# A change to a kernel

A Trainium2 kernel in raw Bass. Each change is traced through the code before it is run; then its result is given, and at the end why.

## The inputs

From the reference program:

~~~python
kernel_name = 'mk_decoder_preln_d1_seqx_r2_945b1c'
~~~

The reference program's inputs, by name, type and shape:

~~~text
x: float32 [4, 1024, 512]
ctx_1024: float32 [4, 64, 512]
mask_Bx1xSxS2_ik1: int32 [4, 1, 1024, 64]
L0_attn_W_qkv: float32 [512, 1536]
L0_attn_W_out: float32 [512, 512]
L0_attn_b_out: float32 [512]
L0_xattn_Wq: float32 [512, 512]
L0_xattn_bq: float32 [512]
L0_xattn_Wk: float32 [512, 512]
L0_xattn_bk: float32 [512]
L0_xattn_Wv: float32 [512, 512]
L0_xattn_bv: float32 [512]
L0_xattn_Wo: float32 [512, 512]
L0_ffn_w1: float32 [512, 2048]
L0_ffn_b1: float32 [2048]
L0_ffn_w2: float32 [2048, 512]
L0_ffn_b2: float32 [512]
~~~

## The kernel

This version passes the check below. Parts that the changes do not touch are left out, as marked.

~~~python
import concourse.bass as bass
from concourse import mybir
from contextlib import ExitStack
P = 128
BATCH, SEQ, E = 4, 1024, 512
EC = E // P
TILE = 512
NB = TILE // P
TILES = BATCH * SEQ // TILE
TILES_PER_BATCH = SEQ // TILE
KEYS = 64
HEADS, HEAD_DIM = 16, 32
PAIRS = HEADS // 2
HEADS_PER_CHUNK = P // HEAD_DIM
# ... lines 15 to 22 left out
STAGES = 3
# ... lines 24 to 26 left out
SELF_BANK = (4, 3)
# ... lines 28 to 40 stand in the diff
FIRST_BANK = (0, 1, 5, 3)
def decoder_layer_program(nc, x, ctxT, mask, wqkvT, woutT, b_out, xwqT, bq, xwkT, bk, xwvT, bv, xwoT,
# ... lines 43 to 49 left out
    def f(ap):
        return ap.bitcast(fp32)
    def cols(n, width=P):
        return slice(n * width, (n + 1) * width)
# ... lines 54 to 59 left out
    with whole:
        def names(stack):
            def sb(name, shape, dt=fp32):
                return stack.enter_context(nc.sbuf_tensor(name, shape, dt))
            def pair(name, shape):
                return sb(name + "_hi", shape, fp32r), sb(name + "_lo", shape, fp32r)
            def sem(name):
                return stack.enter_context(nc.semaphore(name))
# ... lines 68 to 70 left out
        sb, pair, sem = names(whole)
        bank = [whole.enter_context(nc.psum_tensor(f"bank{i}", [P, TILE], fp32)) for i in range(8)]
# ... lines 73 to 77 left out
        raws = sb("raws", [P, 2 * STAGES, E])
# ... lines 79 to 97 left out
        z1_ready, z2_ready, z3_ready = ln1[4], ln2[4], ln3[4]
        z1T_done, z1T_hi, z1T_lo = sem("z1T_done"), sem("z1T_hi"), sem("z1T_lo")
        z2T_done, z2T_hi, z2T_lo = sem("z2T_done"), sem("z2T_hi"), sem("z2T_lo")
        z3T_done, z3T_hi, z3T_lo = sem("z3T_done"), sem("z3T_hi"), sem("z3T_lo")
        filled = sem("filled")
        b_loaded = sem("b_loaded")
        proj_done, x2_ready = sem("proj_done"), sem("x2_ready")
# ... lines 105 to 124 left out
        def transposed_rows(pe, ready, t, i, to_bank, done):
            pe.wait_ge(ready, NB * t + i + 1)
            for c in range(EC):
                last = pe.transpose(bank[to_bank][:, cols(c)], zn[:, i, cols(c)], ident[:, :])
            last.then_inc(done, 1)
        def transpose_high(act, i, from_bank, done, made, t):
            act.wait_ge(done, NB * t + i + 1)
            act.activation(zT[0][:, :, cols(i)], chunks(bank[from_bank][:, :]), ACT.Copy).then_inc(made, 1)
        def transpose_low(dve, i, from_bank, hi_made, made, t):
            dve.wait_ge(hi_made, NB * t + i + 1)
            dve.tensor_tensor(zT[1][:, :, cols(i)], chunks(bank[from_bank][:, :]), f(zT[0][:, :, cols(i)]),
                              ALU.subtract).then_inc(made, 1)
        def transposed_chunks(pe, t, first_bank):
            pe.wait_ge(z1_ready, NB * (t + 1))
            for c in range(EC):
                for i in range(NB):
                    last = pe.transpose(bank[first_bank + c][:, cols(i)], zn[:, i, cols(c)], ident[:, :])
# ... lines 142 to 165 left out
        def second_residual(dve, b, i, slot, banks=PROJ_BANK):
            dve.wait_ge(proj_done, NB * b + i + 1)
            dve.tensor_tensor(resid[:, slot, i, :], bank[banks[i]][:, :], resid[:, slot, i, :], ALU.add
                              ).then_inc(x2_ready, 1)
# ... lines 170 to 177 left out
        with layer:
            sb, pair, sem = names(layer)
# ... lines 180 to 185 left out
            x_in = sb("x_in", [P, NB, E])
            bout_row = sb("bout_row", [P, E])
# ... lines 188 to 193 stand in the diff
            bq_col, bk_col = bias_cols[:, 0:EC], bias_cols[:, EC:2 * EC]
            ctx2 = tuple(q[:, :, 0:BATCH * KEYS].rearrange("p c (b k) -> p c b k", b=BATCH) for q in qo)
            wk = attn
# ... lines 197 to 251 left out
            with setup:
                sb, pair, sem = names(setup)
                PARTS = 8
# ... lines 255 to 272 left out
                with nc.Block() as block:
                    @block.sync
                    def _(sp):
# ... lines 276 to 291 left out
                    def _(act):
# ... lines 293 to 316 left out
                    def _(dve):
# ... lines 318 to 344 left out
                        for c in range(EC):
# ... lines 346 to 357 stand in the diff
                                           base=0, pattern=[[-1, P]], channel_multiplier=1).then_inc(shaped, 1)
# ... lines 359 to 361 left out
                    def _(pe):
                        def fold(first_chunk, banks, done):
                            for c in range(EC):
# ... lines 365 to 370 left out
                                for m in range(EC):
                                    pe.matmul(bank[banks + m][:, :], part[1][:, n % PARTS, cols(m)],
                                              part[0][:, (n + 1) % PARTS, :], start=False, stop=False)
                                    last = pe.matmul(bank[banks + m][:, :], part[0][:, n % PARTS, cols(m)],
# ... lines 375 to 398 left out
            with both:
                sb, pair, sem = names(both)
                yv = pair("yv", [P, EC, TILE])
                scratch = sb("scratch", [P, NB, E])
                turned2 = scratch[:, :, :].rearrange("p n e -> p (n e)").rearrange(
                    "p (c q i t) -> p (c q) i t", c=EC, q=QUADS, i=NB)
                HALVES = cols(0, P // 2), cols(1, P // 2)
                act_in = scratch[:, 0:3, :]
                keysT = raws[:, NB:NB + 2, :].rearrange("p s (b c k) -> p (s b) c k", b=BATCH // 2, c=EC)
                mask_i = sb("mask_i", [P, TILE], i32)
                mask_f = f(mask_i[:, :])
                keys_now = sb("keys_now", [P, EC, KEYS])
                values_now = sb("values_now", [P, E])
                prob = scratch[:, 3, :].rearrange("p (i k) -> p i k", i=NB)
                probT = pair("probT", [P, TILE])
                nmax, nbias = sb("nmax", [P, NB]), sb("nbias", [P, NB])
                sums, den, rden = sb("sums", [P, NB]), sb("den", [P, NB]), sb("rden", [P, NB])
                mask_loaded, mask_ready = sem("mask_loaded"), sem("mask_ready")
# ... lines 417 to 422 stand in the diff
                    sem("s1_large"), sem("s1_masked"), sem("s1_max"), sem("s1_bias"), sem("s1_exp"), sem("s1_den"),
                    sem("s1_rden"), sem("prob_ready"))
                s2_masked, attn_full, attn_lo = sem("s2_masked"), sem("attn_full"), sem("attn_lo")
                keys_done, keys_out, keys_stored = sem("keys_done"), sem("keys_out"), sem("keys_stored")
                kv_loaded, kv_hi, kv_ready = sem("kv_loaded"), sem("kv_hi"), sem("kv_ready")
                x_biased, x1_ready = sem("x_biased"), sem("x1_ready")
                BLOCKS, SECOND = [], []
                for h in range(HEADS_PER_CHUNK):
                    r = cols(h, HEAD_DIM)
                    own, other, low = (
                        part_[cols(at_rows, HEAD_DIM), :, :].rearrange("p (m o) n -> p m o n", o=2)
                        [:, :, h // 2, cols(h % 2, KEYS)]
                        for part_, at_rows in ((kb_hi, h), (kb_hi, (h + 2) % HEADS_PER_CHUNK), (kb_lo, h)))
                    BLOCKS.append(((own, low), keys_now[r, :, :]))
                    SECOND.append((other, keys_now[r, :, :]))
                for h in range(HEADS_PER_CHUNK):
                    r = cols(h % 2, KEYS)
                    BLOCKS.append((
# ... lines 441 to 446 stand in the diff
                def key_chunk(m):
                    return bank[KEY_BANK[m // 2]][:, cols(m % 2, BATCH * KEYS)]
                def pipeline(engine, step, last_step, peeled=0):
# ... lines 450 to 454 left out
                    for t in range(TILES - peeled, TILES):
                        step(t, t - 1, t % 2)
                    last_step(TILES - 1)
                def first(t):
# ... lines 459 to 466 stand in the diff
                    return not (isinstance(a, int) and a >= TILES - 2)
                with nc.Block() as block:
                    @block.sync
                    def _(sp):
# ... lines 471 to 485 left out
                        for n in range(VALUE_PAIRS):
                            sp.wait_ge(values_added, n + 1)
                            for b in (2 * n, 2 * n + 1):
                                for d in range(2):
                                    sp.dma_start(values_dram[b, cols(d, KEYS), :], values[n][cols(b % 2, KEYS), :]
                                                 ).then_inc(values_stored, 16)
# ... lines 492 to 498 stand in the diff
                                if first(a):
                                    sp.wait_ge(values_stored, 32 * BATCH)
                                move_squares(sp, raws, range(QUADS), z1_moved)
# ... lines 502 to 504 left out
                            if b is not None:
                                sp.wait_ge(s2_masked, PAIRS * (b + 1))
# ... lines 507 to 526 left out
                            if b is not None:
                                store_x2(b, 1 - par)
                        def store_x2(b, slot):
                            for i in range(NB):
                                sp.wait_ge(x2_ready, NB * b + i + 1)
                                sp.dma_start(x2_dram[b * NB + i, :, :], resid[:, slot, i, :]
# ... lines 533 to 543 stand in the diff
                                               ALU.subtract).then_inc(attn_lo, 1)
                        def step(a, b, par):
                            if first(a):
                                norm_rstd(pool, mv1, ve1, rstd1, ln1, 1)
# ... lines 548 to 554 stand in the diff
                                pool.wait_ge(x_loaded[i], 16 * (a + 1))
                                pool.tensor_tensor(x_in[:, i, :], x_in[:, i, :], bout_row[:, :], ALU.add
                                                   ).then_inc(x_biased, 1)
# ... lines 558 to 563 stand in the diff
                                for c in range(EC):
# ... lines 565 to 570 stand in the diff
                            norm_rstd(pool, mv3, ve3, rstd3, ln3, 0)
                            for j in range(PAIRS):
# ... lines 573 to 575 left out
                    def _(act):
                        def y_high(a, m):
                            act.wait_ge(y_done, EC * a + m + 1)
                            act.activation(yv[0][:, m, :], bank[y_bank(a, m)][:, :], ACT.Copy).then_inc(y_hi, 1)
                        def v_high(a, i):
                            act.wait_ge(v_done, NB * a + i + 1)
                            act.activation(yv[0][:, i, :], bank[VALUE_BANK[i]][:, :], ACT.Copy).then_inc(v_hi, 1)
# ... lines 583 to 588 stand in the diff
                            act.activation(act_in[:, j % 3, :], act_in[:, j % 3, :], ACT.Silu
# ... lines 590 to 596 stand in the diff
                            for n, r in enumerate(HALVES):
                                act.activation(qo[n][r, m, :], bank[m][r, :], ACT.Identity,
                                               bias=bq_col[r, m:m + 1]).then_inc(q_hi, 1)
                        def weight_high(w, first_chunk, made):
                            for c in range(EC):
                                n = first_chunk + c
                                act.wait_ge(raw_loaded[n % RAWS], 16 * (n // RAWS + 1))
                                act.activation(w[0][:, c, :], raw(n), ACT.Copy).then_inc(made, 1)
                        def z1_high_now(a):
                            act.wait_ge(z1_moved, MOVES * a)
                            act.wait_ge(v_done, NB * a)
                            for c in range(EC):
                                z1_high(c)
                        def z1_high(c):
                            act.activation(by_blocks(zT[0], c), by_quads(c), ACT.Copy).then_inc(z1T_hi, 1)
                        def step(a, b, par):
# ... lines 613 to 640 left out
                            act.activation(probT[0][:, :], bank[PROB_BANK][:, :], ACT.Copy).then_inc(pT_hi, 1)
                            if b is not None:
                                silu(b, 6)
# ... lines 644 to 651 stand in the diff
                                for m in range(EC):
                                    if m % 2 == 0:
                                        act.wait_ge(keys_done, m // 2 + 1)
                                    act.activation(keysT[:, :, m, :], key_chunk(m).rearrange(
# ... lines 656 to 663 stand in the diff
                                y_high(a + 1, 0)
                                y_high(a + 1, 1)
                                if first(a):
                                    for i in range(NB):
                                        act.wait_ge(z2T_done, i + 1)
                                        act.activation(attn[0][:, :, cols(i)], chunks(bank[FIRST_Z2_BANK[i]][:, :]),
                                                       ACT.Copy).then_inc(z2T_hi, 1)
                                else:
                                    act.wait_ge(z2_moved, MOVES * a)
                                    for c in range(EC):
                                        act.activation(by_blocks(attn[0], c), by_quads(c), ACT.Copy
                                                       ).then_inc(z2T_hi, 1)
                                y_high(a + 1, 2)
# ... lines 677 to 683 stand in the diff
                                q_high(b, m)
# ... lines 685 to 707 left out
                    def _(dve):
# ... lines 709 to 716 left out
                        def queries_low(chunks_):
                            for c in chunks_:
                                dve.wait_ge(wq_hi, c + 1)
                                dve.tensor_tensor(wq[1][:, c, :], raw(WQ_CHUNK + c), f(wq[0][:, c, :]),
                                                  ALU.subtract).then_inc(wq_lo, 1)
                        def add_values():
                            dve.wait_ge(bias_loaded, 64)
                            for b in range(VALUE_PAIRS):
                                dve.wait_ge(values_done, b + 1)
                                dve.tensor_tensor(values[b], bank[b][:, :], bv_row[:, :], ALU.add
# ... lines 727 to 732 stand in the diff
                                dve.scalar_tensor_tensor(qo[n][HALVES[1 - n], m, :], bank[m][r, :],
                                                         bq_col[r, m:m + 1], f(qo[n][r, m, :]), ALU.add,
                                                         ALU.subtract).then_inc(q_lo, 1)
                        def mask_scores(b, j, banks=SCORE_BANK):
                            dve.wait_ge(s2_done, PAIRS * b + j + 1)
                            if j >= 3:
                                dve.wait_ge(attn_lo, PAIRS * b + j - 2)
                            dve.scalar_tensor_tensor(act_in[:, j % 3, :], bank[banks[j]][:, :], CROSS_SCALE,
                                                     mask_f[:, :], ALU.mult, ALU.mult).then_inc(s2_masked, 1)
# ... lines 742 to 748 stand in the diff
                            dve.wait_ge(z1T_hi, EC * a + c + 1)
                            dve.tensor_tensor(by_blocks(zT[1], c), by_quads(c), f(by_blocks(zT[0], c)), ALU.subtract
                                              ).then_inc(z1T_lo, 1)
                        def rows_ahead(n, b):
                            if b is not None and first(b):
                                dve.wait_ge(z2T_done, NB)
# ... lines 755 to 757 left out
                        def turn2(a, b):
                            dve.wait_ge(z2_ready, NB * (a + 1))
                            dve.wait_ge(attn_lo, PAIRS * (b + 1))
# ... lines 761 to 764 left out
                        def z2_low(a, c):
                            dve.wait_ge(z2T_hi, EC * a + c + 1)
                            dve.tensor_tensor(by_blocks(attn[1], c), by_quads(c), f(by_blocks(attn[0], c)), ALU.subtract
                                              ).then_inc(z2T_lo, 1)
                        def turn(a, blocks):
                            if more(a):
                                for i in blocks:
                                    dve.transpose(turned[:, :, i, :], zn[:, i, :].rearrange(
                                        "p (b f) -> p b f", f=SQUARE)).then_inc(z1_turned, 1)
                        def mask_now(b):
                            dve.wait_ge(mask_loaded, 32 * (b + 1))
# ... lines 776 to 782 stand in the diff
                            if b is not None:
                                if more(a):
# ... lines 785 to 859 left out
                            for i in range(NB):
# ... lines 861 to 863 left out
                                dve.tensor_tensor(x1_rows(i, par), bank[BLOCK_BANK[i]][:, :], x_in[:, i, :],
                                                  ALU.add).then_inc(x1_ready, 1)
# ... lines 866 to 868 left out
                            dve.wait_ge(x1_ready, NB * (a + 1))
# ... lines 870 to 876 stand in the diff
                            for i in range(NB):
                                dve.bn_aggr(mv2[:, i, :], stats[:, i, :]).then_inc(ln2[1], 1)
                            if more(a):
# ... lines 880 to 894 left out
                                if first(a):
                                    for i in range(NB):
                                        dve.wait_ge(z2T_hi, i + 1)
                                        dve.tensor_tensor(attn[1][:, :, cols(i)],
                                                          chunks(bank[FIRST_Z2_BANK[i]][:, :]),
                                                          f(attn[0][:, :, cols(i)]), ALU.subtract).then_inc(z2T_lo, 1)
# ... lines 901 to 905 left out
                            else:
# ... lines 907 to 924 stand in the diff
                            mask_scores(b, 0, LAST_SCORE_BANK)
# ... lines 926 to 946 left out
                    def _(pe):
                        def project(to_bank, lhs, rhs, done):
                            for c in range(EC):
                                last = product(pe, bank[to_bank][:, :], lhs(c), rhs(c), c == 0, c == EC - 1)
# ... lines 951 to 962 left out
                        def cross_output(b, m, banks=OUT_BANK):
                            pe.wait_ge(attn_lo, PAIRS * b + 2 * m + 2)
                            for n in range(2):
                                j = 2 * m + n
# ... lines 967 to 972 stand in the diff
                            if c == EC - 1:
                                last.then_inc(proj_done, 1)
                        def query_share(source, m, c):
                            last = product(pe, bank[m][:, :], at(wq, c, cols(m)), at(source, c), c == 0, c == EC - 1)
                            if c == EC - 1:
                                last.then_inc(q_done, 1)
                        def queries(b):
                            if first(b):
                                pe.wait_ge(wq_lo, EC)
                                pe.wait_ge(z2T_lo, NB)
                            for m, c in [(m, 0) for m in range(EC)] + [(m, c) for m in range(EC)
                                                                       for c in range(1, EC)]:
# ... lines 985 to 1000 stand in the diff
                            if b is not None:
                                queries(b)
# ... lines 1003 to 1009 stand in the diff
                            if b is None:
# ... lines 1011 to 1014 left out
                            pe.wait_ge(y_lo, EC * (a + 1))
                            if b is not None:
                                pe.wait_ge(s2_masked, PAIRS * b + 1)
# ... lines 1018 to 1020 left out
                            for i in range(NB):
                                for c in range(EC):
                                    pe.matmul(self_scores(i, slice(None)), yv[0][:, c, cols(i)],
                                              zT_parts[:, :, c, cols(i)], start=c == 0, stop=False)
                                    last = pe.matmul(self_scores(i, 1), yv[1][:, c, cols(i)],
                                                     zT[0][:, c, cols(i)], start=False, stop=c == EC - 1)
                                if i % 2 == 1:
                                    last.then_inc(s1_done, 1)
                            if b is not None:
# ... lines 1030 to 1036 stand in the diff
                                cross_scores(2)
# ... lines 1038 to 1043 left out
                            for i in range(NB):
                                last = pe.transpose(bank[PROB_BANK][:, cols(i)], prob[:, i, :], ident[:, :])
# ... lines 1046 to 1052 stand in the diff
                            pe.wait_ge(pT_lo, a + 1)
                            if b is not None:
                                pe.wait_ge(s2_masked, PAIRS * (b + 1))
                            for i in range(NB):
                                pe.wait_ge(v_lo, NB * a + max(i, 1) + 1)
# ... lines 1058 to 1072 stand in the diff
                                    for c in range(EC):
                                        last = product(pe, key_chunk(m), at(wk, c, cols(m)),
                                                       at(ctx2, c), c == 0, c == EC - 1)
                                    if m % 2 == 1:
                                        last.then_inc(keys_done, 1)
                            if more(a):
                                pe.wait_ge(x1_ready, NB * (a + 1))
                                pe.wait_ge(z1T_lo, EC * (a + 2))
                                for m in range(EC):
                                    y_rows(a + 1, m)
                                    if first(a) and m == 1:
                                        pe.wait_ge(keys_out, EC)
                                        for i in range(NB):
# ... lines 1086 to 1101 stand in the diff
                                transposed_rows(pe, z3_ready, 0, i, FIRST_BANK[i], z3T_done)
# ... lines 1103 to 1109 stand in the diff
                            cross_scores(3, LAST_SCORE_BANK)
                            transposed_rows(pe, z3_ready, 0, 2, FIRST_BANK[2], z3T_done)
# ... lines 1112 to 1129 stand in the diff
        feed = ExitStack()
        with feed:
            sb, pair, sem = names(feed)
# ... lines 1133 to 1152 left out
            with nc.Block() as block:
                @block.sync
                def _(sp):
# ... lines 1156 to 1185 left out
                def _(pool):
# ... lines 1187 to 1216 left out
                def _(act):
# ... lines 1218 to 1237 left out
                def _(dve):
# ... lines 1239 to 1276 left out
                def _(pe):
# ... lines 1278 to 1311 left out
def kernel(x, ctx_1024, mask_Bx1xSxS2_ik1, L0_attn_W_qkv, L0_attn_W_out, L0_attn_b_out, L0_xattn_Wq, L0_xattn_bq,
# ... lines 1313 to 1330 left out
    for name, value in laid_out.items():
        a = np.ascontiguousarray(value)
        arrays[f"in_{name}"] = a
        args.append(nc.dram_tensor(f"in_{name}", a.shape, mybir.dt.from_np(a.dtype), kind="ExternalInput").ap())
    args.append(nc.dram_tensor("out_dram", (BATCH, SEQ, E), mybir.dt.float32, kind="ExternalOutput").ap())
# ... lines 1336 to 1338 left out
~~~

## The check

Each version is built for the chip and then run in the instruction-level simulator with its race detector on. The run must end, and the outputs must be finite and agree with the reference within bounds. A version can fail by a data race, a semaphore race, a deadlock, NaN or inf, wrong values, a read of memory that it has not written, or a refusal by the build. The simulator fills memory that was never written with NaN and refuses most reads of bytes that still belong to an earlier tile.

## Change 1, to the kernel above

~~~diff
--- before.py
+++ after.py
@@ -28,13 +28,14 @@
 PROB_BANK = 0
 KEY_BANK = (7, 5)
 SCORE_BANK = (4, 5, 6, 7, 1, 2, 3, 4)
-OUT_BANK = (7, 5, 1, 0)
+OUT_BANK = (7, 5)
+WIDE_BANK = ((7, 5), (1, 0))
 BLOCK_BANK = (2, 3, 4, 6)
-FIRST_Z2_BANK = (7, 5, 0, 1)
-Y_BANK = (2, 3, 4, 6)
+FIRST_Z2_BANK = (2, 3, 4, 6)
+LAST_Z2_BANK = (7, 5, 1, 0)
+Y_BANK = (0, 1, 7, 5)
 FIRST_Y_BANK = (4, 6, 5, 7)
-PROJ_BANK = (7, 5, 1, 0)
-END_PROJ_BANK = (7, 0, 1, 5)
+PROJ_BANK = (2, 3, 4, 6)
 LAST_SCORE_BANK = (6, 7, 4, 5, 2, 6, 3, 4)
 LAST_OUT_BANK = (7, 6, 4, 6)
 LAST_PROJ_BANK = (0, 1, 2, 7)
@@ -188,6 +189,8 @@
             causal = sb("causal", [P, P])
             kb_hi, kb_lo = pair("kb", [P, PAIRS, P])
             vb = pair("vb", [P, PAIRS, P])
+            vb_wide = sb("vb_wide", [P, NB, P], fp32r)
+            o_rest = raws[:, NB:NB + 2, :]
             qo = pair("qo", [P, EC, TILE])
             attn = pair("attn", [P, 4, TILE])
             bias_cols = sb("bias_cols", [P, LINE])
@@ -346,12 +349,12 @@
                             chunk_low(dve, 0, c, 4)
                     @block.gpsimd
                     def _(pool):
-                        for blocks in (kb_lo[:, 0:EC, :], kb_lo[:, EC:PAIRS, :], *(part_[:, :, :] for part_ in (kb_hi, *vb))):
+                        for blocks in (kb_lo[:, 0:EC, :], kb_lo[:, EC:PAIRS, :], *(part_[:, :, :] for part_ in (kb_hi, *vb, vb_wide))):
                             pool.memset(f(blocks), 0.0).then_inc(filled, 1)
                         pool.memset(ident[:, :], 0.0).then_inc(filled, 1)
                         pool.memset(causal[:, :], 0.0).then_inc(filled, 1)
                         pool.memset(minus_half[:, :], -0.5).then_inc(filled, 1)
-                        pool.wait_ge(filled, 8)
+                        pool.wait_ge(filled, 9)
                         pool.affine_select(out=ident[:, :], in_=ident[:, :], compare_op=ALU.not_equal, fill=1.0,
                                            base=0, pattern=[[-1, P]], channel_multiplier=1).then_inc(shaped, 1)
                         pool.affine_select(out=causal[:, :], in_=causal[:, :], compare_op=ALU.is_ge, fill=MASKED,
@@ -417,6 +420,7 @@
                 y_done, s1_done, v_done, pT_done, pv_done = (
                     sem("y_done"), sem("s1_done"), sem("v_done"), sem("pT_done"), sem("pv_done"))
                 q_done, s2_done, o_done = sem("q_done"), sem("s2_done"), sem("o_done")
+                o_rested, o_summed, o_wide_lo = sem("o_rested"), sem("o_summed"), sem("o_wide_lo")
                 y_hi, v_hi, pT_hi, q_hi, o_hi = sem("y_hi"), sem("v_hi"), sem("pT_hi"), sem("q_hi"), sem("o_hi")
                 y_lo, v_lo, pT_lo, q_lo, o_lo = sem("y_lo"), sem("v_lo"), sem("pT_lo"), sem("q_lo"), sem("o_lo")
                 s1_large, s1_masked, s1_max, s1_bias, s1_exp, s1_den, s1_rden, prob_ready = (
@@ -441,6 +445,19 @@
                         tuple(v[r, :, :].rearrange("p (m o) n -> p m o n", o=2)[:, :, h // 2, cols(h, HEAD_DIM)]
                               for v in vb),
                         values_now[r, :].rearrange("p (m h e) -> p m h e", m=EC, e=HEAD_DIM)[:, :, h, :]))
+                NARROW, WIDE = [], []
+                for h in range(HEADS_PER_CHUNK):
+                    r = cols(h % 2, KEYS)
+                    source = values_now[r, :].rearrange("p (m h e) -> p m h e", m=EC, e=HEAD_DIM)[:, :, h, :]
+                    hi, lo = (v[r, :, :].rearrange("p (m o) n -> p m o n", o=2)[:, :, h // 2, cols(h, HEAD_DIM)]
+                              for v in vb)
+                    NARROW.append((hi[:, 0:2, :], lo[:, 0:2, :], source[:, 0:2, :]))
+                    hi, lo = (vb_wide[r, :, :].rearrange("p (m o) n -> p m o n", o=2)
+                              [:, :, h // 2, cols(at_cols, HEAD_DIM)]
+                              for at_cols in (h, (h + 2) % HEADS_PER_CHUNK))
+                    WIDE.append((hi, lo, source[:, 2:EC, :]))
+                KV_HI = len(SECOND + BLOCKS + WIDE)
+                KV_LO = HEADS_PER_CHUNK + len(NARROW + WIDE)
                 def self_scores(i, part_):
                     return bank[SELF_BANK[i // 2]][:, :].rearrange(
                         "p (i s n) -> p i s n", i=2, s=2)[:, i % 2, part_, :]
@@ -459,8 +476,6 @@
                     return isinstance(t, int) and t == 0
                 def y_bank(a, m):
                     return FIRST_Y_BANK[m] if first(a) else Y_BANK[m]
-                def proj_bank(a):
-                    return PROJ_BANK if more(a) else END_PROJ_BANK
                 def more(a):
                     return not (isinstance(a, int) and a == TILES - 1)
                 def twice_more(a):
@@ -492,7 +507,7 @@
                         sp.dma_start(b2_row[:, :], b2.partition_broadcast(P)).then_inc(b_loaded, 16)
                         def step(a, b, par):
                             if b is not None:
-                                sp.wait_ge(kv_ready, len(BLOCKS) * (b + 1))
+                                sp.wait_ge(kv_ready, KV_LO * (b + 1))
                                 load_kv(b + 1)
                             if more(a):
                                 sp.wait_ge(z1_turned, NB * (a + 1))
@@ -533,11 +548,16 @@
                                              ).then_inc(x2_stored[i], 16)
                         def last_step(b):
                             sp.wait_ge(z2_moved, MOVES * (TILES - 2))
+                            sp.wait_ge(o_wide_lo, 2 * (TILES - 1))
                             for c in range(STAGES):
                                 load_ff_weights(sp, c)
                         pipeline(sp, step, last_step, peeled=2)
                     @block.gpsimd
                     def _(pool):
+                        def wide_low(b, m):
+                            pool.wait_ge(o_hi, EC * b + m + 1)
+                            pool.tensor_tensor(qo[1][:, m, :], o_rest[:, m - 2, :], f(qo[0][:, m, :]), ALU.subtract
+                                               ).then_inc(o_wide_lo, 1)
                         def silu_low(b, j):
                             pool.wait_ge(attn_full, PAIRS * b + j + 1)
                             pool.tensor_tensor(attn[1][:, j % 4, :], act_in[:, j % 3, :], f(attn[0][:, j % 4, :]),
@@ -548,7 +568,7 @@
                             if more(a):
                                 pool.wait_ge(z1_ready, NB * (a + 2))
                                 if b is not None:
-                                    pool.wait_ge(kv_ready, len(BLOCKS) * b + HEADS_PER_CHUNK)
+                                    pool.wait_ge(kv_ready, KV_LO * b + HEADS_PER_CHUNK)
                             else:
                                 pool.wait_ge(z2_ready, NB * a)
                             for i in range(NB):
@@ -558,6 +578,7 @@
                             if b is not None:
                                 for j in range(8):
                                     silu_low(b, j)
+                                wide_low(b, 2)
                             else:
                                 pool.wait_ge(prob_ready, NB)
                                 pool.wait_ge(wo_hi, EC)
@@ -565,6 +586,8 @@
                                     pool.tensor_tensor(wo[1][:, c, :], raw(WO_CHUNK + c), f(wo[0][:, c, :]),
                                                        ALU.subtract).then_inc(wo_lo, 1)
                             norm_rstd(pool, mv2, ve2, rstd2, ln2, a)
+                            if b is not None:
+                                wide_low(b, 3)
                             if twice_more(a):
                                 norm_rstd(pool, mv1, ve1, rstd1, ln1, a + 2)
                         def last_step(b):
@@ -583,6 +606,14 @@
                         def o_high(b, m, banks=OUT_BANK):
                             act.wait_ge(o_done, EC * b + m + 1)
                             act.activation(qo[0][:, m, :], bank[banks[m]][:, :], ACT.Copy).then_inc(o_hi, 1)
+                        def wide_rest(b, m):
+                            act.wait_ge(o_done, EC * b + m + 1)
+                            for n, r in enumerate(HALVES):
+                                act.activation(o_rest[r, m - 2, :], bank[WIDE_BANK[m - 2][n]][HALVES[1 - n], :], ACT.Copy
+                                               ).then_inc(o_rested, 1)
+                        def wide_high(b, m):
+                            act.wait_ge(o_summed, 4 * b + 2 * m - 2)
+                            act.activation(qo[0][:, m, :], o_rest[:, m - 2, :], ACT.Copy).then_inc(o_hi, 1)
                         def silu(b, j):
                             act.wait_ge(s2_masked, PAIRS * b + j + 1)
                             act.activation(attn[0][:, j % 4, :], act_in[:, j % 3, :], ACT.Silu)
@@ -590,7 +621,8 @@
                                            ).then_inc(attn_full, 1)
                         def keys_high(b):
                             act.wait_ge(kv_loaded, 32 * (b + 1))
-                            for hi, source in SECOND + [(hi, source) for (hi, _), source in BLOCKS]:
+                            for hi, source in (SECOND + [(hi, source) for (hi, _), source in BLOCKS]
+                                               + [(hi, source) for hi, _, source in WIDE]):
                                 act.activation(hi, source, ACT.Copy).then_inc(kv_hi, 1)
                         def q_high(b, m):
                             act.wait_ge(q_done, EC * b + m + 1)
@@ -644,8 +676,12 @@
                                 v_high(a, 2)
                                 v_high(a, 3)
                                 silu(b, 7)
-                                o_high(b, 2)
-                                o_high(b, 3)
+                                wide_rest(b, 2)
+                                wide_rest(b, 3)
+                                if more(a):
+                                    z1_high_now(a + 1)
+                                wide_high(b, 2)
+                                wide_high(b, 3)
                             else:
                                 v_high(a, 3)
                                 z1_high_now(a + 1)
@@ -656,8 +692,6 @@
                                         "p (b k) -> p b k", b=BATCH), ACT.Identity, bias=bk_col[:, m:m + 1]
                                         ).then_inc(keys_out, 1)
                             if more(a):
-                                if b is not None:
-                                    z1_high_now(a + 1)
                                 if not first(a):
                                     act.wait_ge(z2_turned, NB * a)
                                     move_squares(act, scratch, range(QUADS // 2, QUADS), z2_moved)
@@ -677,7 +711,7 @@
                                 y_high(a + 1, 3)
                             else:
                                 for i in range(NB):
-                                    transpose_high(act, i, BLOCK_BANK[i], z2T_done, z2T_hi, 1)
+                                    transpose_high(act, i, LAST_Z2_BANK[i], z2T_done, z2T_hi, 1)
                         def last_step(b):
                             keys_high(b)
                             for m in range(3):
@@ -727,6 +761,11 @@
                                                   ).then_inc(values_added, 1)
                         def o_low(b, m, banks=OUT_BANK):
                             low(qo, m, banks[m], o_hi, o_lo, EC * b + m + 1)
+                        def wide_sum(b, m):
+                            for n, r in enumerate(HALVES):
+                                dve.wait_ge(o_rested, 4 * b + 2 * (m - 2) + n + 1)
+                                dve.tensor_tensor(o_rest[r, m - 2, :], bank[WIDE_BANK[m - 2][n]][r, :], o_rest[r, m - 2, :],
+                                                  ALU.add).then_inc(o_summed, 1)
                         def q_low(b, m):
                             for n, r in enumerate(HALVES):
                                 dve.wait_ge(q_hi, 2 * (EC * b + m) + n + 1)
@@ -742,7 +781,7 @@
                         def x1_rows(i, par):
                             return resid[:, par, i, :]
                         def start_step(b):
-                            dve.wait_ge(kv_hi, len(SECOND + BLOCKS) * b + len(SECOND) + HEADS_PER_CHUNK)
+                            dve.wait_ge(kv_hi, KV_HI * b + len(SECOND) + HEADS_PER_CHUNK)
                             for (hi, lo), source in BLOCKS[:HEADS_PER_CHUNK]:
                                 dve.tensor_tensor(lo, source, f(hi), ALU.subtract).then_inc(kv_ready, 1)
                         def z1_low(a, c):
@@ -776,7 +815,11 @@
                             dve.tensor_scalar(mask_f[:, :], mask_i[:, :], 0.0, None, ALU.not_equal
                                               ).then_inc(mask_ready, 1)
                         def values_low(b):
-                            dve.wait_ge(kv_hi, len(SECOND + BLOCKS) * (b + 1))
+                            dve.wait_ge(kv_hi, KV_HI * (b + 1))
+                            for hi, lo, source in NARROW + WIDE:
+                                dve.tensor_tensor(lo, source, f(hi), ALU.subtract).then_inc(kv_ready, 1)
+                        def last_values_low(b):
+                            dve.wait_ge(kv_hi, KV_HI * (b + 1))
                             for (hi, lo), source in BLOCKS[HEADS_PER_CHUNK:]:
                                 dve.tensor_tensor(lo, source, f(hi), ALU.subtract).then_inc(kv_ready, 1)
                         def step(a, b, par):
@@ -870,7 +913,7 @@
                             dve.nop(nofuse=True)
                             for i in range(NB):
                                 if b is not None and i in (1, 2):
-                                    o_low(b, i + 1)
+                                    wide_sum(b, i + 1)
                                 dve.bn_stats(stats[:, i, :], x1_rows(i, par)).then_inc(ln2[0], 1)
                             dve.wait_ge(ln2[0], NB * (a + 1))
                             dve.nop(nofuse=True)
@@ -907,18 +950,18 @@
                                 next_stats(dve, TILES, (0, 1))
                                 norm_rows(dve, lambda i: x1_rows(i, par), mv2, rstd2, ln2, a)
                                 for i in range(3):
-                                    second_residual(dve, b, i, 1 - par, END_PROJ_BANK)
+                                    second_residual(dve, b, i, 1 - par)
                                 for i in range(NB):
-                                    transpose_low(dve, i, BLOCK_BANK[i], z2T_hi, z2T_lo, a)
+                                    transpose_low(dve, i, LAST_Z2_BANK[i], z2T_hi, z2T_lo, a)
                                 next_stats(dve, TILES, (2, 3))
-                                second_residual(dve, b, 3, 1 - par, END_PROJ_BANK)
+                                second_residual(dve, b, 3, 1 - par)
                         def last_step(b):
                             aggregate(dve, TILES, mv3, ln3)
                             start_step(b)
                             dve.wait_ge(z2T_done, 2 * NB)
                             norm_rows(dve, lambda i: x_in[:, i, :], mv3, rstd3, ln3, 0)
                             q_low(b, 0)
-                            values_low(b)
+                            last_values_low(b)
                             q_low(b, 1)
                             mask_now(b)
                             dve.wait_ge(mask_ready, b + 1)
@@ -967,6 +1010,15 @@
                                 last = product(pe, bank[banks[m]][:, :], at(vb, j), at(attn, j % 4),
                                                n == 0, n == 1)
                             last.then_inc(o_done, 1)
+                        def wide_output(b, m):
+                            pe.wait_ge(attn_lo, PAIRS * b + 2 * m + 2)
+                            for n in range(2):
+                                j = 2 * m + n
+                                to = bank[WIDE_BANK[m - 2][n]][:, :]
+                                pe.matmul(to, vb_wide[:, j - NB, :], attn[1][:, j % 4, :], start=True, stop=False)
+                                last = pe.matmul(to, vb_wide[:, j - NB, :], attn[0][:, j % 4, :],
+                                                 start=False, stop=True)
+                            last.then_inc(o_done, 1)
                         def output_share(i, c, banks):
                             last = product(pe, bank[banks[i]][:, :], at(qo, c, cols(i)), at(wo, c),
                                            c == 0, c == EC - 1)
@@ -985,16 +1037,16 @@
                                 if m == 0 and not first(b):
                                     pe.wait_ge(z2T_lo, EC * b + c + 1)
                                 if c == 0:
-                                    if m >= 2:
-                                        pe.wait_ge(y_lo, EC * (b + 1) + m - 1)
+                                    if m < 2:
+                                        pe.wait_ge(y_lo, EC * (b + 1) + m + 1)
                                     elif not first(b):
-                                        pe.wait_ge(x2_ready, NB * b - m)
+                                        pe.wait_ge(x2_ready, NB * b - 5 + m)
                                 query_share(attn, m, c)
                         def last_queries(b, chunks_):
                             pe.wait_ge(z2T_lo, NB * (b + 1))
                             for m in chunks_:
-                                if m < 2:
-                                    pe.wait_ge(x2_ready, NB * b - 2 + m)
+                                if m >= 2:
+                                    pe.wait_ge(x2_ready, NB * b - 5 + m)
                                 for c in range(EC):
                                     query_share(zT, m, c)
                         def step(a, b, par):
@@ -1003,7 +1055,7 @@
                                 if not first(b):
                                     pe.wait_ge(x2_ready, NB * b)
                                 pe.wait_ge(y_lo, EC * (a + 1))
-                                pe.wait_ge(kv_ready, len(BLOCKS) * b + HEADS_PER_CHUNK)
+                                pe.wait_ge(kv_ready, KV_LO * b + HEADS_PER_CHUNK)
                                 for m in range(2):
                                     pe.wait_ge(q_lo, 2 * (EC * b + m + 1))
                                     cross_scores(m)
@@ -1030,7 +1082,7 @@
                                 pe.wait_ge(s2_masked, PAIRS * b + 3)
                             value_rows(1)
                             if b is not None:
-                                pe.wait_ge(kv_ready, len(BLOCKS) * (b + 1))
+                                pe.wait_ge(kv_ready, KV_LO * (b + 1))
                                 pe.wait_ge(s2_masked, PAIRS * b + 4)
                                 cross_output(b, 0)
                                 cross_output(b, 1)
@@ -1046,7 +1098,7 @@
                             last.then_inc(pT_done, 1)
                             if b is not None:
                                 for i in (2, 3):
-                                    pe.wait_ge(o_lo, EC * b + i - 1)
+                                    pe.wait_ge(o_lo, 2 * b + i - 1)
                                     value_rows(i)
                             else:
                                 value_rows(3)
@@ -1058,15 +1110,19 @@
                                 product(pe, bank[BLOCK_BANK[i]][:, :], at(probT, cols(i)), at(yv, i), True, True
                                         ).then_inc(pv_done, 1)
                             if b is not None:
-                                cross_output(b, 2)
-                                cross_output(b, 3)
+                                wide_output(b, 2)
+                                wide_output(b, 3)
                                 if first(b):
                                     pe.wait_ge(wo_lo, EC)
-                                for i in range(NB if more(a) else 3):
-                                    for c in range(EC):
-                                        if i == 0:
-                                            pe.wait_ge(o_lo, EC * b + c + 1)
-                                        output_share(i, c, proj_bank(a))
+                                for c in range(EC):
+                                    if c < 2:
+                                        pe.wait_ge(o_lo, 2 * b + c + 1)
+                                    else:
+                                        pe.wait_ge(o_wide_lo, 2 * b + c - 1)
+                                    for i in range(NB if more(a) else 3):
+                                        if c == 0:
+                                            pe.wait_ge(x1_ready, NB * a + i + 1)
+                                        output_share(i, c, PROJ_BANK)
                             else:
                                 pe.wait_ge(wk_lo, EC)
                                 for m in range(EC):
@@ -1086,16 +1142,17 @@
                                             transposed_rows(pe, z2_ready, a, i, FIRST_Z2_BANK[i], z2T_done)
                             else:
                                 for i in range(NB):
-                                    transposed_rows(pe, z2_ready, a, i, BLOCK_BANK[i], z2T_done)
+                                    transposed_rows(pe, z2_ready, a, i, LAST_Z2_BANK[i], z2T_done)
+                                pe.wait_ge(x1_ready, NB * (a + 1))
                                 for c in range(EC):
-                                    output_share(3, c, END_PROJ_BANK)
+                                    output_share(3, c, PROJ_BANK)
                         def last_step(b):
                             last_queries(b, range(3))
-                            pe.wait_ge(kv_ready, len(BLOCKS) * b + HEADS_PER_CHUNK)
+                            pe.wait_ge(kv_ready, KV_LO * b + HEADS_PER_CHUNK)
+                            pe.wait_ge(x2_ready, NB * b)
                             pe.wait_ge(q_lo, 2 * (EC * b + 1))
                             cross_scores(0, LAST_SCORE_BANK)
                             last_queries(b, [3])
-                            pe.wait_ge(x2_ready, NB * b)
                             pe.wait_ge(q_lo, 2 * (EC * b + 2))
                             cross_scores(1, LAST_SCORE_BANK)
                             for i in range(2):
@@ -1103,7 +1160,7 @@
                             pe.wait_ge(q_lo, 2 * (EC * b + 3))
                             pe.wait_ge(s2_masked, PAIRS * b + 2)
                             cross_scores(2, LAST_SCORE_BANK)
-                            pe.wait_ge(kv_ready, len(BLOCKS) * (b + 1))
+                            pe.wait_ge(kv_ready, KV_LO * b + len(BLOCKS))
                             cross_output(b, 0, LAST_OUT_BANK)
                             pe.wait_ge(q_lo, 2 * (EC * b + 4))
                             pe.wait_ge(s2_masked, PAIRS * b + 4)
@@ -1112,18 +1169,18 @@
                             pe.wait_ge(s2_masked, PAIRS * b + 6)
                             cross_output(b, 1, LAST_OUT_BANK)
                             pe.wait_ge(z3T_lo, 2)
-                            pe.wait_ge(o_lo, EC * b + 1)
+                            pe.wait_ge(o_lo, 2 * b + 1)
                             for i in range(NB):
                                 output_share(i, 0, LAST_PROJ_BANK)
                             pe.wait_ge(s2_masked, PAIRS * (b + 1))
-                            pe.wait_ge(o_lo, EC * b + 2)
+                            pe.wait_ge(o_lo, 2 * b + 2)
                             for i in range(NB):
                                 output_share(i, 1, LAST_PROJ_BANK)
                             cross_output(b, 2, LAST_OUT_BANK)
                             cross_output(b, 3, LAST_OUT_BANK)
                             transposed_rows(pe, z3_ready, 0, 3, FIRST_BANK[3], z3T_done)
                             for c in (2, 3):
-                                pe.wait_ge(o_lo, EC * b + c + 1)
+                                pe.wait_ge(o_lo, 2 * b + c + 1)
                                 for i in range(NB):
                                     output_share(i, c, LAST_PROJ_BANK)
                         pipeline(pe, step, last_step, peeled=2)
~~~

### Trace

1. Hunks in order.
- Constants: `OUT_BANK` (7,5); new `WIDE_BANK` ((7,5),(1,0)), `LAST_Z2_BANK` (7,5,1,0); `FIRST_Z2_BANK`, `PROJ_BANK` become (2,3,4,6); `Y_BANK` (0,1,7,5).
- New `vb_wide` [128,4,128] fp32r; `o_rest` aliases `raws[:, 4:6, :]`, the bytes of `keysT`.
- Pool memsets `vb_wide`; the `filled` wait goes from 8 to 9.
- New semaphores `o_rested`, `o_summed`, `o_wide_lo`.
- `NARROW`, `WIDE`, `KV_HI`, `KV_LO`; every `kv_hi` and `kv_ready` count is rescaled.
- SP `last_step` waits on `o_wide_lo` 14 before `load_ff_weights`.
- Pool: `wide_low` for chunks 2 and 3.
- ACT: `wide_rest`, `wide_high` replace `o_high` 2,3; `keys_high` adds WIDE; `z1_high_now` moves earlier.
- DVE: `wide_sum` replaces `o_low` 2,3; `values_low` and `last_values_low`; last-step banks.
- PE: `wide_output`; new waits in `queries` and `last_queries`; the projection loop is reordered with `x1_ready` waits; `o_lo` counts use 2 per tile.

2. `filled`. The first loop has kb_lo twice, kb_hi, vb twice and vb_wide, which gives 6. With ident, causal and minus_half the total is 9, matching the wait. The old total was 8.

3. kv counts. BLOCKS holds 8 entries, SECOND 4, WIDE 4, NARROW 4. `KV_HI` = 16 is what `keys_high` emits. `KV_LO` = 4+8 = 12 per step. In `last_step` b=7: 84+4 = 88, then `last_values_low` adds 4 for 92, and PE waits `KV_LO * b + len(BLOCKS)` = 92. `start_step` waits 16b+8, the key hi copies. All of these are reachable.

4. Other counts.
- `o_lo` has 2 increments per step for b=0..6, so 14. The last step waits 15, 16, 17, 18.
- `o_hi` and `o_done` stay at 4 per step.
- `o_summed` for m=2 waits 4b+2 and for m=3 waits 4b+4, which matches two increments per `wide_sum`.
- `o_rested` waits are 4b+1..4b+4.
- `o_wide_lo` ends at 14, the SP wait.
- The body of `low` is left out; it is passed `EC * b + m + 1` for `o_hi`, which is consistent.

5. Wide arithmetic. Pair j=2m+n holds heads h=2n, 2n+1, at rows `cols(h % 2, KEYS)`. For n=0, hi sits in columns 0:64 and lo in 64:128. For n=1, hi sits in 64:128 and lo in 0:64. So bank[n] holds the hi product on HALVES[n] and the lo product on HALVES[1-n]. `wide_rest` copies HALVES[1-n] into `o_rest[HALVES[n]]`, and `wide_sum` adds bank[n][HALVES[n]]. The result is (hi+lo)·(attn hi+lo) at the head's own partitions. `j - NB` = 0..3 equals (m-2)·2+n, and `attn[j % 4]` uses slots 0..3 after `attn_lo` 8b+2m+2. The values are right.

6. Operand legality.
- ACT copies PSUM partitions 64:128 to SBUF 0:64, one input with a quadrant-aligned start. DVE `q_low` already shifts halves between input and output.
- `wide_sum` has one PSUM input and one SBUF input on the same partitions.
- `wide_low` is all SBUF, as Pool requires.
- The WIDE low op has `source` and `hi` both on rows r.
- Each wide group opens with `start=True` and fills a whole bank.

7. Can ACT and DVE collide in a wide bank? ACT reads bank[n][HALVES[1-n]]. DVE reads that bank only after the `o_rested` increment of that same copy. Chunk 3 uses different banks (1,0). Closed by `dve.wait_ge(o_rested, ...)`.

8. May `wide_output` overwrite banks 7, 5, 1, 0?
- Banks 7 and 5 were read by `o_low` 0,1; PE waits `o_lo, 2 * b + i - 1` = 2b+1, 2b+2 first.
- Bank 0 (probT) is covered by `pT_lo`.
- Bank 1 (score 4) is covered by `s2_masked` 8(b+1).
- The `VALUE_BANK` line is left out. PE's `v_lo` waits run to 4a+4 before this point, so they cover any of these banks.

9. Projection into 2, 3, 4, 6. These are `BLOCK_BANK`, read by the x1 add; `x1_ready, NB * a + i + 1` guards each at c=0. For the last tile's i=3, `x1_ready` 32 guards it.
Is there a cycle? The PE projection at c=2 needs `o_wide_lo` 2b+1, which needs Pool `wide_low` 2, ACT `wide_high` and DVE `wide_sum`. `wide_sum` follows the x1 adds, which need only `pv_done`. At c=3, Pool first runs `norm_rstd` on `ln2`, which needs DVE `bn_aggr`, and that does not depend on the projection. ACT's `z1_high_now` waits `z1_moved` and `v_done`, neither of which waits for this tile's `wide_output`. No cycle appears in the printed lines.

10. `y_rows(a+1)` into 0, 1, 7, 5 after the wide reads. `o_wide_lo` 2b+2 implies `o_hi`, then `o_summed` 4b+4, then all `o_rested`. PE waited on this at c=3. The same chain covers the `LAST_Z2_BANK` transposes at a=7.

11. `queries(b)` writes banks 0..3 at the start of step a=b+1.
- Banks 0,1 held y(a) chunks 0,1; the wait is `y_lo` 4a+m+1.
- Banks 2,3 held projection i=0,1 of tile b-1, whose increments are 4(b-1)+1 and +2. With b=3, m=2: 12-5+2 = 9 = 4·2+1, correct.
- For b=0, `z2T_lo` NB covers the FIRST_Z2 reads of 2,3,4,6.
- At a=0, y(1) now goes to 0,1,7,5. `wk_lo`, `x1_ready` 4 and `keys_out` (placed before m=2) precede it. `keys_out` covers the key reads of banks 7 and 5.
- Are the step-0 readers of banks 0 and 1 finished? Bank 0 is covered by `pT_lo`; bank 1, if a value bank, by `v_lo`.
- FIRST_Z2 banks follow `x1_ready` 4.
- Scores into 4..7 wait `x2_ready` 4b and `y_lo` 4(a+1).

12. Last step. `last_queries` waits `z2T_lo` 32 (banks 1,0) and `x2_ready` 25 for bank 2. Score 0 goes to bank 6, so `x2_ready` 28 is moved ahead of it. Bank 3 is also covered by 28.

13. `o_rest` aliasing.
- `keysT` is read by the key store to DRAM. `load_kv(0)` presumably waits `keys_stored`; that line is left out. If it does, `kv_loaded` precedes `keys_high(0)` on ACT and so `wide_rest`.
- If weight raws lie in slots 4,5, they are covered by `wq_lo` and `wk_lo`, which PE waits on before `o_done`. `wo_lo` is waited on by PE only after `wide_output`. Pool's `wo` low ops precede `silu_low` in its queue, and `attn_lo` gates `wide_output`; the `ln2` increments of step 0 also follow them.
- How much of `raws` `move_squares(sp, raws, ...)` reads is left out. A turned tile is 4×512 floats, four slots, which fits slots 0:4.
- Across tiles, `wide_rest(b+1)` follows `o_done`, which follows PE's `o_wide_lo` 2b+2 wait. That orders it after Pool's read.
- The feed-forward loads are guarded by `o_wide_lo` 14.

14. `vb_wide` and `qo` reuse.
- `keys_high(b+1)` rewrites `vb_wide`. ACT has already waited `o_done` 4b+4, so PE's reads are finished.
- `values_low` runs after `o_rested`, with the same effect.
- After the memsets, `vb` lo chunks 2,3 are written only in the last step, where they are read after `kv_ready` 92.
- `qo[0/1][:, 2:4]` were read by the scores. Those finish before `o_done`, since matmuls complete in order per the Trainium skill, "TensorE: Matmul & The Clock Gate".
- SBUF grows by 2 KiB per partition; the total cannot be formed.

15. Weighing. No certain fault was found: the counts agree, each new bank has a guarding wait, and no cycle appears. The riskiest access is `wide_rest` writing `raws[:, 4:6]`. It is closed across tiles by `pe.wait_ge(o_wide_lo, 2 * b + c - 1)`, and on the first trip by a chain that runs partly through omitted lines. The remaining risks are a race there or in the moved `z1_high_now`, and the SBUF space. A pass is expected.

Verdict before the run: it passes the check (chance of passing: 66 in 100).

### Result

The version passed the check.

## Why change 1 passed

A near version read memory that it had not written, or went out of bounds:

~~~text
RuntimeError: Attempt to read data for sbuf tensor vb_wide (id: 44) accessed memory that's potentially conflicting with
  - part_lo (line 64, 
~~~

From that version to this one:

~~~diff
--- before.py
+++ after.py
@@ -190,4 +190,5 @@
             kb_hi, kb_lo = pair("kb", [P, PAIRS, P])
             vb = pair("vb", [P, PAIRS, P])
+            vb_wide = sb("vb_wide", [P, NB, P], fp32r)
             o_rest = raws[:, NB:NB + 2, :]
             qo = pair("qo", [P, EC, TILE])
@@ -349,10 +350,10 @@
                     @block.gpsimd
                     def _(pool):
-                        for blocks in (kb_lo[:, 0:EC, :], kb_lo[:, EC:PAIRS, :], *(part_[:, :, :] for part_ in (kb_hi, *vb))):
+                        for blocks in (kb_lo[:, 0:EC, :], kb_lo[:, EC:PAIRS, :], *(part_[:, :, :] for part_ in (kb_hi, *vb, vb_wide))):
                             pool.memset(f(blocks), 0.0).then_inc(filled, 1)
                         pool.memset(ident[:, :], 0.0).then_inc(filled, 1)
                         pool.memset(causal[:, :], 0.0).then_inc(filled, 1)
                         pool.memset(minus_half[:, :], -0.5).then_inc(filled, 1)
-                        pool.wait_ge(filled, 8)
+                        pool.wait_ge(filled, 9)
                         pool.affine_select(out=ident[:, :], in_=ident[:, :], compare_op=ALU.not_equal, fill=1.0,
                                            base=0, pattern=[[-1, P]], channel_multiplier=1).then_inc(shaped, 1)
@@ -403,5 +404,4 @@
                 yv = pair("yv", [P, EC, TILE])
                 scratch = sb("scratch", [P, NB, E])
-                vb_wide = sb("vb_wide", [P, NB, P], fp32r)
                 turned2 = scratch[:, :, :].rearrange("p n e -> p (n e)").rearrange(
                     "p (c q i t) -> p (c q) i t", c=EC, q=QUADS, i=NB)
~~~

The weakest place is the contents of `vb_wide`. `wide_output` feeds whole slices `vb_wide[:, j - NB, :]` to the matmul, 128 × 128 each. The WIDE copies fill only part of a slice: for pair n, the heads 2n and 2n+1 each write 64 rows (`cols(h % 2, KEYS)`) by two 32-column blocks, columns h and (h + 2) % 4. That is 2 × 64 × 64 = 8192 of 16384 elements; the other half must be zero.

The passing version supplies it: `vb_wide` is allocated in the `layer` scope beside `vb`, so it exists during setup, joins Pool's memset loop (six memsets, plus three, `pool.wait_ge(filled, 9)`), and the off-block half is written once and not written again in the printed lines.

The near version allocated `vb_wide` inside `both`, after the `setup` scope closed, with no memset. Its bytes had belonged to `part_lo`, presumably the low half of setup's `part` pair (its allocation is left out), and the message names that tensor: a read of `vb_wide` "potentially conflicting with" `part_lo`. The message does not name the instruction; likely it is the first `pe.matmul` of `wide_output`. The deciding rule is the simulator's: it refuses most reads of bytes that still belong to an earlier tensor, so bytes should be written under the tensor's own name before they are read. `kb_hi`, `kb_lo` and `vb` are also filled only in part by the head copies (`kb_hi` by half, `kb_lo` and `vb` by a quarter), and the same memset loop protects them. On a chip, stale weights would likely enter the product (not run).

The trace in hindsight. The counts in steps 2 to 4 and the bank checks in steps 8 to 12 decided it. No step's conclusion is provably false. Step 9's "which need only `pv_done`" is too narrow: the printed x1 add also reads `x_in`, which Pool biases ahead of `wide_low` in its queue, so no cycle follows from it. Step 2 counted the `vb_wide` memset only toward `filled` = 9; no step noted that WIDE writes half of each slice and the matmul reads the rest, the risk the near version shows. Step 5's "The values are right" rests on those zeros. Steps 4, 8 and 13 rested on left-out lines (`low`, `VALUE_BANK`, `load_kv`, the extent of `move_squares`), step 13 partly on a guess. The pass settles, for the simulator, the first-trip `o_rest` ordering, the moved `z1_high_now` and the SBUF space.

To carry over. When a change adds a block-structured matmul operand that later copies fill only in part, count the elements written against those the matmul reads. Check that a memset under the tensor's own name covers the rest, and that the tensor is allocated in a scope that is open when the memset runs.
